# Patch embedding, rotary attention and quantised gated feed-forward over 64 images

A Trainium2 kernel in raw Bass, and a series of changes to it. Each change is traced through the code, then its result is given.

The kernel carries 64 images of 198 tokens through patch embedding, layer norm, attention with rotary queries and keys, and a quantised feed-forward part, in 99 tiles of 128 tokens. Each engine runs its own stream, and counted semaphores order every hand-over; `half_steps` and `projection_steps` lay out at which step each image's attention and each tile's projection stand. GpSimd rotates queries and keys into `qkp`, the tensor engine transposes them, the scalar engine copies them to `qkd`, and DMAs spread them over the even rows of the ring `qkT`, which holds 792 tokens in three query groups and three key groups. The vector engine takes the negated row maxima of the rounded scores; these are transposed, copied to `nmaxT` and placed in rows 31, 63, 95 and 127 of the query groups, where the key rows hold 1.0. The second score matmul therefore already subtracts the maximum before `exps`, and the weighted values are divided by `den` in `normalise`.

## The inputs

The reference program's inputs, by name, type and shape:

~~~text
x: float32 [64, 3, 224, 224]
cls_tok: float32 [1, 1, 192]
L0_tok_W_lin: float32 [192, 768]
L0_tok_b_lin: float32 [192]
L0_tok_cls_token: float32 [1, 192]
L0_attn_w_qkv: float32 [576, 192]
L0_attn_w_proj: float32 [192, 192]
L0_attn_b_proj: float32 [192]
L0_ffn_w_in: float32 [1024, 192]
L0_ffn_g_in: float32 [192]
L0_ffn_w_out: float32 [192, 512]
L0_ffn_g_out: float32 [512]
~~~

## The kernel

This version passes the check below. Parts that the changes do not touch are left out, as marked.

~~~python
from contextlib import ExitStack
import numpy as np
import concourse.bass as bass
from concourse import mybir
ALU = mybir.AluOpType
ACT = mybir.ActivationFunctionType
F32 = mybir.dt.float32
F32R = mybir.dt.float32r
BF16 = mybir.dt.bfloat16
AX = mybir.AxisListType
IMGS = 64
GRID = 14
PATCHES = GRID * GRID
TOKENS = PATCHES + 2
TT = TOKENS // 2
TILE = 128
TILES = IMGS * TOKENS // TILE
KDIM = 768
KC = KDIM // 128
D = 192
DC = D // 2
REST = D - 128
HEADS = 12
DH = D // HEADS
GROUPS = 3
PAIRS = HEADS // 2
QK = 2 * D
FF = 512
FC = FF // 128
LN_EPS = 1e-5
NORM_EPS = 1e-6
EPS_Q = 1e-5
MAGIC = 12582912.0
BANK = 512
KEEP = 4
LATE = 1
XSLOT = 3
XPLACES = XSLOT * TOKENS
TABS = 6
TAB = D + 2 * DH
TBUF = 4
FBUF = 8
FIRST_TABS = 4
HRING = 24
VSLOT = 3
VRING = 6
VHEAD = 2 * DH
VROW = HEADS * VHEAD
DENS = HEADS * TOKENS // 22
QRING = 4 * TOKENS
ORING = 8 * TILE
def first_image(i):
    return TILE * i // TOKENS
def final_image(i):
    return (TILE * i + TILE - 1) // TOKENS
def final_tile(b):
    return (TOKENS * b + TOKENS - 1) // TILE
def half_steps():
    top, turn, soft, out = [], [], [], []
    for b in range(IMGS):
        for g in range(GROUPS):
            top.append(max(top[-1] + 1 if top else 0, 2 * (final_tile(b) + 4) + 2))
        turn.append(top[-1])
        for g in range(GROUPS):
            soft.append(max(soft[-1] + 1 if soft else 0, turn[-1] + 2))
        out.append(soft[-1] + 7)
    return top, turn, soft, out
MAX_AT, NMAX_AT, EXP_AT, OUT_AT = half_steps()
def projection_steps():
    steps = []
    for i in range(TILES):
        steps.append(max(steps[-1] + 1 if steps else 0, (OUT_AT[final_image(i)] + -1) // 2))
    return steps
PROJ_AT = projection_steps()
STEPS = PROJ_AT[-1] + 9
def tile_at(s):
    return [s] if 0 <= s < TILES else []
def at(when, s):
    return [when.index(s)] if s in when else []
def token_runs(i):
    runs, p = [], 0
    while p < TILE:
        half, at = divmod((TILE * i + p) % TOKENS, TT)
        n = min(TILE - p, TT - at)
        runs.append((p, half, at, n))
        p += n
    return runs
def qk_count(i):
    return sum(16 * len(pieces(TILE * n, TILE, QRING)) for n in range(i % 2, i + 1, 2))
def beyond(i):
    return max(0, TILE * i % XPLACES + TILE - XPLACES)
def pieces(at, size, ring):
    at %= ring
    n = min(size, ring - at)
    return [(at, 0, n)] + ([(0, n, size - n)] if n < size else [])
def copies(stretches, size, ring):
    return np.cumsum([len(pieces(size * n, size, ring)) for n in range(stretches)]).tolist()
Q_COPIES = copies(TILES, TILE, QRING)
O_COPIES = copies(IMGS, TOKENS, ORING)
MARGINS = np.cumsum([beyond(i) > 2 for i in range(TILES)]).tolist()
def runs_loaded(i, ring):
    return sum(len(token_runs(n)) for n in range(i % ring, i + 1, ring))
def tab_count(i):
    return 16 * (i // TABS + 1) + (16 * (3 * len(token_runs(0)) - 1) if i % TABS == 0 else 0)
def build(nc, ins, out):
    (x_d, wlin_d, bias_d, wqkv_d, wproj_d, bproj_d, win_d, wout_d, gin_d, gout_d,
     cos_d, sin_d, ident_d, onehot_d) = ins
    out_rows = out.rearrange("a n d -> (a n) d")
    tab_d = nc.dram_tensor("joined", (2 * TOKENS, TAB), F32, kind="Internal").ap()
    rden_d = nc.dram_tensor("rden_kept", (2, 4, GROUPS * TOKENS), F32, kind="Internal").ap()
    with ExitStack() as ctx:
        def sb(name, shape, dt=F32):
            return ctx.enter_context(nc.sbuf_tensor(name, shape, dt))
        def pb(name, shape, dt=F32):
            return ctx.enter_context(nc.psum_tensor(name, shape, dt))
        def sem(name):
            return ctx.enter_context(nc.semaphore(name))
# ... lines 118 to 137 left out
        qk = sb("qk", [128, 2, QK])
        ropec = sb("ropec", [128, QK])
        ropes = sb("ropes", [128, QK])
        qkp = sb("qkp", [128, 2, QK])
        qkd = sb("qkd", [128, 2, GROUPS, TILE])
        qkT = sb("qkT", [128, 2 * GROUPS, QRING])
        qkTr = sb("qkTr", [128, 2 * GROUPS, QRING], F32R)
        nmax = sb("nmax", [TT, 2, 2, HEADS])
        nmaxT = sb("nmaxT", [HEADS, 2, TOKENS])
        vt = sb("vt", [128, VSLOT, VROW])
        vaug = sb("vaug", [TT, VRING, 2, VROW])
        prob = sb("prob", [TT, 2, HEADS, TOKENS])
        osb = sb("osb", [128, 2, GROUPS, TOKENS])
        den = sb("den", [DENS, 2, 22])
        rden = sb("rden", [DENS, 2, 22])
# ... lines 153 to 222 left out
        rope_parts = sem("rope_parts")
        rope_done = sem("rope_done")
        qkT_cleared = sem("qkT_cleared")
        qkT_ready = sem("qkT_ready")
        qkT_copied = sem("qkT_copied")
        qk_placed = [sem(f"qk_placed{p}") for p in range(2)]
        qkT_rounded = sem("qkT_rounded")
        maxin_ready = sem("maxin_ready")
        max_done = sem("max_done")
        nmaxT_ready = sem("nmaxT_ready")
        nmaxT_copied = sem("nmaxT_copied")
        nmax_placed = [sem(f"nmax_placed{p}") for p in range(2)]
        st_ready = sem("st_ready")
        exp_done = sem("exp_done")
# ... lines 237 to 275 left out
        SETUP_POOL = 2
        ATTN_LOADS = 16 * 6
        FFN_LOADS = 16 * 6
        SUM_STEP = 7
# ... lines 280 to 282 left out
        def _(sp):
            def load(b):
                if b >= XSLOT:
                    sp.wait_ge(embedded, final_tile(b - XSLOT) + 1)
                at = TOKENS * (b % XSLOT)
                sp.dma_start(xp[:, :, at + TOKENS - PATCHES:at + TOKENS], x_d[b, :, :, :])\
                    .then_inc(x_loaded[b % XSLOT], 16)
            def load_margin(i):
                if MARGINS[i] > 1:
                    sp.wait_ge(embedded, MARGINS.index(MARGINS[i] - 1) + 1)
                n = beyond(i) - (TOKENS - PATCHES)
                at = XPLACES + TOKENS - PATCHES
                sp.dma_start(xp[:, :, at:at + n], x_d[final_image(i), :, :, 0:n]).then_inc(margin_loaded, 16)
            def load_tab(i):
                if i >= TABS:
                    sp.wait_ge(rope_done, i - TABS + 1)
                at = TILE * i % TOKENS
                sp.dma_start(tab[:, i % TABS, :], tab_d[at:at + TILE, :]).then_inc(tab_loaded[i % TABS], 16)
            def load_tab_parts(i):
                for p, half, at, n in token_runs(i):
                    for lo, hi, part in ((0, D, bias_d[at:at + n, half, :]), (D, D + DH, cos_d[at:at + n, half, D:D + DH]),
                                         (D + DH, TAB, sin_d[at:at + n, half, D:D + DH])):
                        sp.dma_start(tab[p:p + n, i % TABS, lo:hi], part).then_inc(tab_loaded[i % TABS], 16)
            def prepare(i):
                if beyond(i) > TOKENS - PATCHES:
                    load_margin(i)
                if i >= FIRST_TABS:
                    load_tab(i)
                for b in range(1, IMGS - XSLOT):
                    if final_tile(b) == i - 2:
                        load(b + XSLOT)
            def place_v(i):
                sp.wait_ge(v_copied, i + 1)
                over = (TILE * (i + 1) - 1) // TOKENS - VRING
                if over >= 0:
                    sp.wait_ge(pv_ready, GROUPS * (over + 1))
                for p, half, at, n in token_runs(i):
                    b = (TILE * i + p) // TOKENS
                    sp.dma_start(vaug[at:at + n, b % VRING, half, 0:VROW], vt[p:p + n, i % VSLOT, :])\
                        .then_inc(v_placed[i % VSLOT], 16)
            def place_qk(i):
                if i == 0:
                    sp.wait_ge(qkT_cleared, 2)
                sp.wait_ge(qkT_copied, i + 1)
                over = (TILE * (i + 1) - 1 - QRING) // TOKENS
                if over >= 0:
                    sp.wait_ge(st_ready, 3 * over + 3)
                for place, lo, n in pieces(TILE * i, TILE, QRING):
                    sp.dma_start(qkT[0:128:2, :, place:place + n],
                                 qkd[:, i % 2, :, lo:lo + n]).then_inc(qk_placed[i % 2], 16)
            def place_o(b):
                sp.wait_ge(o_copied, 3 * b + 3)
                if b >= 2:
                    sp.wait_ge(rden_ready, b - 1)
                    sp.wait_ge(onT_ready, O_COPIES[b - 2])
                sp.dma_start(den[:, b % 2, :], osb[1:128:32, b % 2, :, :].rearrange("p g n -> p (g n)"))\
                    .then_inc(den_placed[b % 2], 16)
                sp.dma_start(onum[0:64, b % 2, :, :], osb[0:128:2, b % 2, 0:GROUPS:2, :]).then_inc(num_placed[b % 2], 16)
                sp.dma_start(onum[64:128, b % 2, 0, :], osb[0:128:2, b % 2, 1, :]).then_inc(num_placed[b % 2], 16)
            def keep_rden(b):
                sp.wait_ge(rden_ready, b + 1)
                if b >= 2:
                    sp.wait_ge(rec_placed[b % 2], 48 * (b // 2))
                sp.dma_start(rden_d[b % 2].rearrange("r (e n) -> (r e) n", n=22), rden[:, b % 2, :]).then_inc(rden_stored[b % 2], 16)
            def place_rec(b):
                sp.wait_ge(rden_stored[b % 2], 16 * (b // 2 + 1))
                if b == 0:
                    sp.wait_ge(filler_set, 2)
                if b >= 2:
                    sp.wait_ge(onT_ready, O_COPIES[b - 2])
                for g in range(GROUPS):
                    heads = rden_d[b % 2, :, g * TOKENS:(g + 1) * TOKENS].unsqueeze(1).broadcast_to([4, DH, TOKENS])
                    sp.dma_start(orec[64 * (g % 2):64 * (g % 2) + 64, b % 2, g // 2, :], heads).then_inc(rec_placed[b % 2], 16)
            def place_max(b):
                sp.wait_ge(nmaxT_copied, b + 1)
                place = TOKENS * b % QRING
                sp.dma_start(qkT[31:128:32, 0:GROUPS, place:place + TOKENS], nmaxT[:, b % 2, :])\
                    .then_inc(nmax_placed[b % 2], 16)
            def store(i):
                sp.wait_ge(out_ready, i + 1)
                if i >= TBUF:
                    sp.wait_ge(stored[i % TBUF], 16 * (i // TBUF))
                sp.dma_start(out_rows[TILE * i:TILE * (i + 1), :], h[:, i % HRING, :]).then_inc(stored[i % TBUF], 16)
            first = slice(TOKENS - PATCHES, TOKENS)
            sp.dma_start(xp[:, 0:KC // 2, first], x_d[0, :, 0:KC // 2, :]).then_inc(x_begun, 16)
            sp.dma_start(xp[:, KC // 2:KC, first], x_d[0, :, KC // 2:KC, :]).then_inc(x_loaded[0], 16)
            load_tab_parts(0)
            load(1)
            sp.wait_ge(tables_joined, 16 * 6)
            for i in range(1, FIRST_TABS):
                load_tab(i)
            load(2)
            load(XSLOT)
            for s in range(-1, STEPS):
                for b in at(OUT_AT, 2 * s + 5):
                    place_o(b)
                for b in at(NMAX_AT, 2 * s - 1):
                    place_max(b)
                for b in at(OUT_AT, 2 * s + 4):
                    place_o(b)
                for i in tile_at(s - 4):
# ... lines 384 to 400 left out
            for p in range(TBUF):
                sp.wait_ge(stored[p], 16 * len(range(p, TILES, TBUF)))
        @block.tensor
        def _(pe):
            last_turn = [0] * 4
            freed_by = [None] * 4
            def take(use, size, freed, count):
                k = min(range(5 - size), key=lambda n: (max(last_turn[n:n + size]), sum(last_turn[n:n + size])))
                for n in range(k, k + size):
                    if freed_by[n] is not None:
                        pe.wait_ge(*freed_by[n])
                    freed_by[n] = (freed, count) if freed else None
                    last_turn[n] = len(bank_of) + 1
                bank_of[use] = k
                return k
            def take_score(freed, count):
                if score_freed[0] is not None:
                    pe.wait_ge(*score_freed[0])
                score_freed[0] = (freed, count)
            score_freed = [None]
            def weight_sums():
                pe.wait_ge(setup_dve, 3)
                k = take("win", 1, weights_ready, 1)
                pe.matmul(turn[:, k, 0:1], ones[0:DC, :], wabs[0:DC, 0:1], start=True, stop=True).then_inc(wsum_ready, 1)
                k = take("wout", 1, weights_ready, 2)
                pe.matmul(turn[:, k, 0:1], ones[:, :], wabs[:, 1:2], start=True, stop=True).then_inc(wsum_ready, 1)
            def keep_busy(s):
                k = take(("idle", s), 1, None, 0)
                for c in range(KEEP):
                    pe.matmul(turn[:, k, 0:D], ident[:, :], wlin[:, c, :], start=True, stop=True)
            def embed(i):
# ... lines 432 to 440 left out
                k = take(("embed", i), 1, h_ready, i + 1)
                place = TILE * i % XPLACES
                for c in range(KC):
                    if i == 0 and c == KC // 2:
                        pe.wait_ge(loaded_embed, 16)
                        pe.wait_ge(x_loaded[0], 16)
                    last = pe.matmul(turn[:, k, 0:D], xp[:, c, place:place + TILE], wlin[:, c, :],
                                     start=(c == 0), stop=(c == KC - 1))
                last.then_inc(embedded, 1)
            def transpose_xn(i):
                if i == 0:
                    pe.wait_ge(loaded_attn, ATTN_LOADS)
                pe.wait_ge(xn_ready, i + 1)
                k = take(("xnT", i), 1, xT_copied, i + 1)
                for c in range(2):
                    last = pe.transpose(turn[0:DC, k, c * TILE:(c + 1) * TILE], xn[:, i % 2, c * DC:(c + 1) * DC],
                                        ident[:, :])
                last.then_inc(xnT_ready, 1)
            def project_qk(i):
                pe.wait_ge(xT_copied, i + 1)
                k = take(("qk", i), 1, qk_copied, i + 1)
                for c in range(2):
                    last = pe.matmul(turn[:, k, 0:QK], xT[:, i % 2, c, :], wqkv[:, c, 0:QK],
                                     start=(c == 0), stop=(c == 1))
                last.then_inc(qk_ready, 1)
            def transpose_qk(i):
                pe.wait_ge(rope_done, i + 1)
                k = take(("qkT", i), 1, qkT_copied, i + 1)
                for c in range(GROUPS):
                    last = pe.transpose(turn[:, k, c * TILE:(c + 1) * TILE], qkp[:, i % 2, c * 128:(c + 1) * 128],
                                        ident[:, :])
                last.then_inc(qkT_ready, 1)
            def max_scores(n):
                b, g = divmod(n, GROUPS)
                pe.wait_ge(qkT_rounded, Q_COPIES[final_tile(b)])
                take_score(max_done, n + 1)
                place = TOKENS * b % QRING
                for t in range(2):
                    for r in range(4):
                        rows = slice(32 * r, 32 * r + 31)
                        last = pe.matmul(score[0:TT, r, t * TOKENS:(t + 1) * TOKENS],
                                         qkTr[rows, g, place + t * TT:place + (t + 1) * TT],
                                         qkTr[rows, GROUPS + g, place:place + TOKENS], start=True, stop=True)
                last.then_inc(maxin_ready, 1)
            def transpose_max(b):
                pe.wait_ge(max_done, 3 * b + 3)
                k = take(("nmaxT", b), 1, nmaxT_copied, b + 1)
                for t in range(2):
                    last = pe.transpose(turn[0:HEADS, k, t * TT:(t + 1) * TT], nmax[:, b % 2, t, :], ident[0:TT, 0:TT])
                last.then_inc(nmaxT_ready, 1)
            def exp_scores(n):
                b, g = divmod(n, GROUPS)
                pe.wait_ge(nmax_placed[b % 2], 16 * (b // 2 + 1))
                take_score(exp_done, n + 1)
                place = TOKENS * b % QRING
                for t in range(2):
                    for r in range(4):
                        rows = slice(32 * r, 32 * r + 32)
                        last = pe.matmul(score[0:TT, r, t * TOKENS:(t + 1) * TOKENS],
                                         qkT[rows, GROUPS + g, place + t * TT:place + (t + 1) * TT],
                                         qkT[rows, g, place:place + TOKENS], start=True, stop=True)
                last.then_inc(st_ready, 1)
            def project_v(i):
                pe.wait_ge(xT_copied, i + 1)
                k = take(("v", i), 1, v_copied, i + 1)
                for c in range(2):
                    last = pe.matmul(turn[:, k, 0:D], xT[:, i % 2, c, :], wqkv[:, c, QK:3 * D],
                                     start=(c == 0), stop=(c == 1))
                last.then_inc(v_ready, 1)
            def weigh_values(n):
                b, g = divmod(n, GROUPS)
                pe.wait_ge(exp_done, n + 1)
                for i in range(TOKENS * b // TILE, final_tile(b) + 1):
                    pe.wait_ge(v_placed[i % VSLOT], 16 * runs_loaded(i, VSLOT))
                k = take(("pv", n), 1, o_copied, n + 1)
                for t in range(2):
# ... lines 517 to 521 left out
            def project_out(i):
                pe.wait_ge(onT_ready, O_COPIES[final_image(i)])
                k = take(("proj", i), 1, h2_ready, i + 1)
                place = TILE * i % ORING
                pe.matmul(turn[:, k, 0:D], onT[:, 0, place:place + TILE], wproj[:, 0, :], start=True, stop=False)
                pe.matmul(turn[:, k, 0:D], onT[0:REST + 1, 1, place:place + TILE], wproj[0:REST + 1, 1, :], start=False, stop=True)\
                    .then_inc(proj_ready, 1)
            def transpose_xr(i):
                if i == 0:
                    pe.wait_ge(ident_ready, 1)
                pe.wait_ge(xi_ready, i + 1)
                k = take(("xiT", i), 1, xiT_copied, i + 1)
                for c in range(2):
                    last = pe.transpose(turnb[0:DC, k, c * TILE:(c + 1) * TILE], xi[:, i % 2, c * DC:(c + 1) * DC],
                                        identb[:, :])
                last.then_inc(xiT_ready, 1)
            def ffn_in(i):
# ... lines 539 to 541 left out
                k = take(("ffin", i), 2, y_ready, i + 1)
                for half in range(2):
                    for c in range(2):
                        last = pe.matmul(turn[:, k + half, :], xiT[:, i % TBUF, c, :],
                                         winq[:, c, half * FF:(half + 1) * FF], start=(c == 0), stop=(c == 1))
                last.then_inc(ffin_ready, 1)
            def transpose_yr(i):
                pe.wait_ge(yi_ready, i + 1)
                k = take(("yiT", i), 1, yiT_copied, i + 1)
                for c in range(FC):
                    last = pe.transpose(turnb[:, k, c * TILE:(c + 1) * TILE], yi[:, i % 2, c * 128:(c + 1) * 128],
                                        identb[:, :])
                last.then_inc(yiT_ready, 1)
            def ffn_out(i):
                if i == 0:
                    pe.wait_ge(weights_ready, 4)
                pe.wait_ge(yiT_copied, i + 1)
                k = take(("ffout", i), 1, out_ready, i + 1)
                for c in range(FC):
                    last = pe.matmul(turn[:, k, 0:D], yiT[:, i % 2, c, :], woutq[:, c, :],
                                     start=(c == 0), stop=(c == FC - 1))
                last.then_inc(ffout_ready, 1)
# ... lines 564 to 606 left out
        @block.scalar
        def _(act):
            def copy_xT(i):
                act.wait_ge(xnT_ready, i + 1)
                if i >= 2:
                    act.wait_ge(qk_ready, i - 1)
                    act.wait_ge(v_ready, i - 1)
                act.activation(xT[:, i % 2, :, :], turn[0:DC, bank_of["xnT", i], 0:2 * TILE].rearrange("p (c n) -> p c n", c=2),
                               ACT.Copy).then_inc(xT_copied, 1)
            def copy_qk(i):
                act.wait_ge(qk_ready, i + 1)
                if i >= 2:
                    act.wait_ge(rope_parts, 2 * (i - 1))
                act.activation(qk[:, i % 2, :], turn[:, bank_of["qk", i], 0:QK], ACT.Copy).then_inc(qk_copied, 1)
            def copy_qkT(i):
                act.wait_ge(qkT_ready, i + 1)
                if i >= 2:
                    act.wait_ge(qk_placed[i % 2], qk_count(i - 2))
                act.activation(qkd[:, i % 2, :, :], turn[:, bank_of["qkT", i], 0:QK].rearrange("p (g n) -> p g n", g=GROUPS),
                               ACT.Copy).then_inc(qkT_copied, 1)
            def copy_maxT(b):
                act.wait_ge(nmaxT_ready, b + 1)
                if b >= 2:
                    act.wait_ge(nmax_placed[b % 2], 16 * (b // 2))
                act.activation(nmaxT[:, b % 2, :], turn[0:HEADS, bank_of["nmaxT", b], 0:TOKENS], ACT.Copy).then_inc(nmaxT_copied, 1)
            def exps(n):
                b, g = divmod(n, GROUPS)
                act.wait_ge(st_ready, n + 1)
                if b >= 1:
                    act.wait_ge(pv_ready, n - GROUPS + 1)
                act.activation(prob[:, :, 4 * g:4 * g + 4, :].rearrange("p t r n -> p r t n"),
                               score[0:TT, :, 0:2 * TOKENS].rearrange("p r (t n) -> p r t n", t=2), ACT.Exp,
                               scale=DH ** -0.5).then_inc(exp_done, 1)
            def copy_v(i):
                act.wait_ge(v_ready, i + 1)
                if i >= VSLOT:
                    act.wait_ge(v_placed[i % VSLOT], 16 * runs_loaded(i - VSLOT, VSLOT))
                act.activation(vt[:, i % VSLOT, 0:VROW:2],
                               turn[:, bank_of["v", i], 0:D], ACT.Copy).then_inc(v_copied, 1)
            def copy_o(n):
                b, g = divmod(n, GROUPS)
                act.wait_ge(pv_ready, n + 1)
                if b >= 2:
                    act.wait_ge(den_placed[b % 2], 16 * (b // 2))
                    act.wait_ge(num_placed[b % 2], 32 * (b // 2))
                act.activation(osb[:, b % 2, g, :], turn[:, bank_of["pv", n], 0:TOKENS], ACT.Copy).then_inc(o_copied, 1)
            def copy_xiT(i):
                act.wait_ge(xiT_ready, i + 1)
                if i >= TBUF:
                    act.wait_ge(ffin_ready, i - TBUF + 1)
                act.activation(xiT[:, i % TBUF, :, :], turnb[0:DC, bank_of["xiT", i], 0:2 * TILE].rearrange("p (c n) -> p c n", c=2),
                               ACT.Copy).then_inc(xiT_copied, 1)
            def tanh_gate(i):
                act.wait_ge(ffin_ready, i + 1)
                act.wait_ge(qx, 4 * i + 4)
                if i >= 2:
                    act.wait_ge(ag_ready, i - 1)
                act.activation(th[:, i % 2, :], turn[:, bank_of["ffin", i] + 1, :], ACT.Tanh, scale=fxh[:, i % TBUF:i % TBUF + 1])\
                    .then_inc(tanh_ready, 1)
            def sum_squares(i):
                act.wait_ge(y_ready, i + 1)
                if i >= 1:
                    act.wait_ge(ss_ready, i)
                act.activation(junk[:, :], y[:, i % 2, :], ACT.Square, accum_out=ss[:, i % TBUF:i % TBUF + 1])\
                    .then_inc(ss_ready, 1)
            def round_x(i):
                act.wait_ge(qx, 4 * i + 4)
                if i >= 1:
                    act.wait_ge(xi_ready, i)
                act.activation(xr[:, :], u[:, i % TBUF, :], ACT.Copy, scale=sx[:, i % TBUF:i % TBUF + 1],
                               bias=MAGIC).then_inc(xr_ready, 1)
            def even_x(i):
                act.wait_ge(xr_ready, i + 1)
                if i >= 2:
                    act.wait_ge(xiT_ready, i - 1)
                act.activation(xi[:, i % 2, :], xr[:, :], ACT.Copy, bias=-MAGIC).then_inc(xi_ready, 1)
            def even_y(i):
                act.wait_ge(yr_ready, i + 1)
                if i >= 2:
                    act.wait_ge(yiT_ready, i - 1)
                act.activation(yi[:, i % 2, :], yr[:, :], ACT.Copy, bias=-MAGIC).then_inc(yi_ready, 1)
            def round_y(i):
                act.wait_ge(qy, 4 * i + 4)
                if i >= 1:
                    act.wait_ge(yi_ready, i)
                act.activation(yr[:, :], yg[:, i % 2, :], ACT.Copy, scale=sy[:, i % TBUF:i % TBUF + 1],
                               bias=MAGIC).then_inc(yr_ready, 1)
            def copy_yiT(i):
                act.wait_ge(yiT_ready, i + 1)
                if i >= 2:
                    act.wait_ge(ffout_ready, i - 1)
                act.activation(yiT[:, i % 2, :, :], turnb[:, bank_of["yiT", i], 0:FF].rearrange("p (c n) -> p c n", c=FC),
                               ACT.Copy).then_inc(yiT_copied, 1)
# ... lines 700 to 709 left out
            def load_ffn():
                for t, d in ((win, win_d), (wout, wout_d)):
                    act.dma_start(t, d).then_inc(loaded_ffn, 16)
                for t, d in ((gin, gin_d), (gout, gout_d)):
                    act.dma_start(t[0:TT, :], d).then_inc(loaded_ffn, 16)
                    act.dma_start(t[TT:128, :], d[0:128 - TT, :]).then_inc(loaded_ffn, 16)
# ... lines 716 to 756 left out
        def _(dve):
            def sum_weights():
                dve.wait_ge(loaded_attn, ATTN_LOADS)
                dve.tensor_copy(identb[:, :], ident[:, :]).then_inc(ident_ready, 1)
                dve.wait_ge(loaded_ffn, FFN_LOADS)
                dve.tensor_reduce(wabs[0:DC, 0:1], win[:, :, :], AX.XY, ALU.add, apply_absolute_value=True)\
                    .then_inc(setup_dve, 1)
                dve.tensor_reduce(wabs[:, 1:2], wout[:, :, :], AX.XY, ALU.add, apply_absolute_value=True)\
                    .then_inc(setup_dve, 1)
            def scale_weights():
# ... lines 767 to 775 left out
                dve.wait_ge(setup_dve, 6)
                dve.tensor_scalar(win[:, :, :], win[:, :, :], wscale[0:DC, 0:1], MAGIC, ALU.mult, ALU.add)\
                    .then_inc(setup_dve, 1)
            def round_win():
                dve.wait_ge(setup_dve, 7)
                dve.tensor_scalar(win[:, :, :], win[:, :, :], MAGIC + 1.0, MAGIC - 1.0, ALU.min, ALU.max)\
                    .then_inc(setup_dve, 1)
                dve.wait_ge(setup_dve, 8)
                dve.tensor_scalar(winq[:, :, :], win[:, :, :], MAGIC, None, ALU.subtract).then_inc(weights_ready, 1)
            def round_wout():
                dve.tensor_scalar(wout[:, :, :], wout[:, :, :], wscale[:, 1:2], MAGIC, ALU.mult, ALU.add)\
                    .then_inc(setup_dve, 1)
                dve.wait_ge(setup_dve, 9)
                dve.tensor_scalar(wout[:, :, :], wout[:, :, :], MAGIC + 1.0, MAGIC - 1.0, ALU.min, ALU.max)\
                    .then_inc(setup_dve, 1)
                dve.wait_ge(setup_dve, 10)
                dve.tensor_scalar(woutq[:, :, :], wout[:, :, :], MAGIC, None, ALU.subtract).then_inc(weights_ready, 1)
            def add_bias(i):
                dve.wait_ge(embedded, i + 1)
                dve.wait_ge(tab_loaded[i % TABS], tab_count(i))
                if i >= HRING:
                    dve.wait_ge(stored[i % TBUF], 16 * ((i - HRING) // TBUF + 1))
                dve.tensor_tensor(h[:, i % HRING, :], turn[:, bank_of["embed", i], 0:D], tab[:, i % TABS, 0:D], ALU.add).then_inc(h_ready, 1)
            def stats(i, entered, st, mv, done):
                dve.wait_ge(entered, i + 1)
                dve.bn_stats(st[:, i % TBUF, :], h[:, i % HRING, :]).then_inc(done, 1)
                dve.wait_ge(done, 2 * i + 1)
                dve.bn_aggr(mv[:, i % TBUF, :], st[:, i % TBUF, :]).then_inc(done, 1)
            def row_max(n):
                b, g = divmod(n, GROUPS)
                dve.wait_ge(maxin_ready, n + 1)
                if b >= 2:
                    dve.wait_ge(nmaxT_ready, b - 1)
                dve.tensor_reduce(nmax[:, b % 2, :, g:HEADS:GROUPS].rearrange("p t r -> p r t"),
                                  score[0:TT, :, 0:2 * TOKENS].rearrange("p r (t n) -> p r t n", t=2),
                                  AX.X, ALU.max, negate=True).then_inc(max_done, 1)
            def invert(b):
                dve.wait_ge(den_placed[b % 2], 16 * (b // 2 + 1))
                if b >= 2:
                    dve.wait_ge(rden_stored[b % 2], 16 * (b // 2))
                dve.reciprocal(rden[:, b % 2, :], den[:, b % 2, :]).then_inc(rden_ready, 1)
            def normalise(b):
                dve.wait_ge(num_placed[b % 2], 32 * (b // 2 + 1))
                dve.wait_ge(rec_placed[b % 2], 48 * (b // 2 + 1))
                over = (TOKENS * (b + 1) - 1 - ORING) // TILE
                if over >= 0:
                    dve.wait_ge(proj_ready, over + 1)
                for place, lo, n in pieces(TOKENS * b, TOKENS, ORING):
                    dve.tensor_tensor(onT[:, :, place:place + n], onum[:, b % 2, :, lo:lo + n], orec[:, b % 2, :, lo:lo + n],
                                      ALU.mult).then_inc(onT_ready, 1)
            def residual(i):
                dve.wait_ge(proj_ready, i + 1)
                dve.tensor_tensor(h[:, i % HRING, :], turn[:, bank_of["proj", i], 0:D], h[:, i % HRING, :], ALU.add).then_inc(h2_ready, 1)
            def gain_x(i):
                dve.wait_ge(stats2, 2 * i + 2)
                if i >= TBUF:
                    dve.wait_ge(xr_ready, i - TBUF + 1)
# ... lines 833 to 838 left out
            def quant_scalars(i, chain, top, norm, a, r, scale, step, unit):
                c = slice(i % TBUF, i % TBUF + 1)
                dve.tensor_scalar(a[:, c], top[:, c], norm[:, c], EPS_Q, ALU.mult, ALU.max).then_inc(chain, 1)
                dve.wait_ge(chain, 4 * i + 1)
                dve.reciprocal(r[:, c], a[:, c]).then_inc(chain, 1)
                e = i % step.shape[1]
                dve.tensor_scalar(step[:, e:e + 1], a[:, c], unit, 1.0 / 127.0, ALU.mult, ALU.mult).then_inc(chain, 1)
                dve.wait_ge(chain, 4 * i + 2)
                dve.tensor_scalar(scale[:, c], norm[:, c], r[:, c], 127.0, ALU.mult, ALU.mult).then_inc(chain, 1)
            def quant_x(i):
                dve.wait_ge(amax_ready, i + 1)
                dve.wait_ge(norm2, 2 * i + 2)
                if i >= TBUF:
                    dve.wait_ge(norm3, 5 * (i - TBUF) + 1)
                quant_scalars(i, qx, amax, rstd2, ax, rx, sx, fxh, wstep[:, 0:1])
            def gated(i):
                dve.wait_ge(tanh_ready, i + 1)
                dve.scalar_tensor_tensor(out=ag[:, i % 2, :], in0=th[:, i % 2, :], scalar=1.0, in1=turn[:, bank_of["ffin", i] + 1, :],
                                         op0=ALU.add, op1=ALU.mult).then_inc(ag_ready, 1)
                dve.wait_ge(ag_ready, i + 1)
                if i >= 2:
# ... lines 860 to 862 left out
            def max_y(i):
                dve.wait_ge(yg_ready, i + 1)
                dve.tensor_reduce(amaxy[:, i % TBUF:i % TBUF + 1], yg[:, i % 2, :], AX.X, ALU.max,
                                  apply_absolute_value=True).then_inc(amaxy_ready, 1)
            def quant_y(i):
                dve.wait_ge(amaxy_ready, i + 1)
                dve.wait_ge(norm3, 5 * i + 5)
                quant_scalars(i, qy, amaxy, kap3, ay, ry, sy, fy, wstep[:, 1:2])
            def finish(i):
                dve.wait_ge(ffout_ready, i + 1)
                dve.wait_ge(qy, 4 * i + 4)
                dve.scalar_tensor_tensor(out=h[:, i % HRING, :], in0=turn[:, bank_of["ffout", i], 0:D],
                                         scalar=fy[:, i % FBUF:i % FBUF + 1], in1=h[:, i % HRING, :],
                                         op0=ALU.mult, op1=ALU.add).then_inc(out_ready, 1)
            for k in range(XSLOT + 1):
                dve.memset(xp[:, :, TOKENS * k:TOKENS * k + TOKENS - PATCHES], 0.0).then_inc(x_zeroed, 1)
            dve.memset(ones[:, :], 1.0).then_inc(setup_dve, 1)
            dve.memset(onum[64:128, :, 1, :], 1.0).then_inc(filler_set, 1)
            dve.memset(orec[64:128, :, 1, :], 1.0).then_inc(filler_set, 1)
            dve.memset(qkT[:, 0:GROUPS, :], 0.0).then_inc(qkT_cleared, 1)
            dve.memset(qkT[:, GROUPS:2 * GROUPS, :], 1.0).then_inc(qkT_cleared, 1)
            for s in range(-1, STEPS):
                if s == SUM_STEP:
# ... lines 886 to 925 left out
        def _(pool):
# ... lines 927 to 929 left out
            def norm_x(i):
                c = slice(i % TBUF, i % TBUF + 1)
                pool.wait_ge(stats1, 2 * i + 2)
                pool.tensor_scalar(ve1[:, c], mv1[:, i % TBUF, 1:2], LN_EPS, None, ALU.add).then_inc(norm1, 1)
                pool.tensor_scalar(nm1[:, c], mv1[:, i % TBUF, 0:1], -1.0, None, ALU.mult).then_inc(norm1, 1)
                pool.wait_ge(norm1, 3 * i + 2)
                pool.tensor_tensor(rstd1[:, c], ve1[:, c], mhalf[:, :], ALU.pow).then_inc(norm1, 1)
                pool.wait_ge(norm1, 3 * i + 3)
                if i >= 2:
                    pool.wait_ge(xnT_ready, i - 1)
                pool.tensor_scalar(xn[:, i % 2, :], h[:, i % HRING, :], nm1[:, c], rstd1[:, c], ALU.add, ALU.mult)\
                    .then_inc(xn_ready, 1)
            def rotate(i):
                pool.wait_ge(qk_copied, i + 1)
                pool.wait_ge(tab_loaded[i % TABS], tab_count(i))
                if i >= 1:
                    pool.wait_ge(rope_done, i)
                shape = [128, 2 * HEADS, DH // 2, 2]
                cos, sin = (tab[:, i % TABS, D + k * DH:D + (k + 1) * DH].rearrange("p (e f) -> p e f", f=2).unsqueeze(1).broadcast_to(shape)
                            for k in range(2))
                src = qk[:, i % 2, :].rearrange("p (h e f) -> p h e f", e=DH // 2, f=2)
                pool.tensor_tensor(ropec[:, :].rearrange("p (h e f) -> p h e f", e=DH // 2, f=2), src, cos, ALU.mult)\
                    .then_inc(rope_parts, 1)
                pool.tensor_tensor(ropes[:, :].rearrange("p (h e f) -> p h e f", e=DH // 2, f=2), src[:, :, :, ::-1],
                                   sin, ALU.mult).then_inc(rope_parts, 1)
                pool.wait_ge(rope_parts, 2 * i + 2)
                if i >= 2:
                    pool.wait_ge(qkT_ready, i - 1)
                pool.tensor_tensor(qkp[:, i % 2, :].rearrange("p (c d h) -> p h c d", c=GROUPS, h=2),
                                   *(r[:, :].rearrange("p (h c d) -> p h c d", c=GROUPS, h=2) for r in (ropec, ropes)),
                                   ALU.add).then_inc(rope_done, 1)
            def round_qkT(i):
                pool.wait_ge(qk_placed[i % 2], qk_count(i))
                over = (TILE * (i + 1) - 1 - QRING) // TOKENS
                if over >= 0:
                    pool.wait_ge(maxin_ready, 3 * over + 3)
                for place, _, n in pieces(TILE * i, TILE, QRING):
                    pool.tensor_copy(qkTr[:, :, place:place + n], qkT[:, :, place:place + n]).then_inc(qkT_rounded, 1)
            def norm_factor(i):
                c = slice(i % TBUF, i % TBUF + 1)
                pool.wait_ge(stats2, 2 * i + 2)
                pool.tensor_scalar(ve2[:, c], mv2[:, i % TBUF, 1:2], 1.0 + NORM_EPS, LN_EPS * NORM_EPS,
                                   ALU.mult, ALU.add).then_inc(norm2, 1)
                pool.wait_ge(norm2, 2 * i + 1)
                pool.tensor_tensor(rstd2[:, c], ve2[:, c], mhalf[:, :], ALU.pow).then_inc(norm2, 1)
            def gain_y(i):
                pool.wait_ge(y_ready, i + 1)
                if i >= 2:
                    pool.wait_ge(yr_ready, i - 1)
                pool.tensor_tensor(yg[:, i % 2, :], y[:, i % 2, :], gout[:, :], ALU.mult).then_inc(yg_ready, 1)
            def norm_y(i):
                c = slice(i % TBUF, i % TBUF + 1)
                pool.wait_ge(qx, 4 * i + 4)
                pool.tensor_scalar(kap[:, c], fxh[:, c], fxh[:, c], 2.0, ALU.mult, ALU.mult).then_inc(norm3, 1)
# ... lines 984 to 986 left out
                pool.wait_ge(norm3, 5 * i + 2)
                pool.tensor_scalar(vmean[:, c], vsq[:, c], 1.0 / FF, NORM_EPS, ALU.mult, ALU.add).then_inc(norm3, 1)
                pool.wait_ge(norm3, 5 * i + 3)
                pool.tensor_tensor(vpow[:, c], vmean[:, c], mhalf[:, :], ALU.pow).then_inc(norm3, 1)
# ... lines 991 to 1005 left out
def rope_tables():
    inv = (np.float32(1.0) / np.float32(10000.0) ** (np.arange(0, DH, 2, dtype=np.float32) / np.float32(DH)))
    freq = np.arange(TOKENS, dtype=np.float32)[:, None] * inv.astype(np.float32)[None, :]
    freq = np.repeat(freq, 2, axis=-1)
    cos, sin = np.cos(freq), np.sin(freq)
    sin = sin * np.tile(np.array([-1.0, 1.0], np.float32), DH // 2)
    scale = np.float32(DH ** -0.5)
    both = [np.concatenate([np.tile(a * scale, (1, HEADS)), np.tile(a, (1, HEADS))], axis=1) for a in (cos, sin)]
    return [np.ascontiguousarray(a.reshape(2, TT, QK).transpose(1, 0, 2), np.float32) for a in both]
def kernel(x, cls_tok, L0_tok_W_lin, L0_tok_b_lin, L0_tok_cls_token, L0_attn_w_qkv, L0_attn_w_proj,
           L0_attn_b_proj, L0_ffn_w_in, L0_ffn_g_in, L0_ffn_w_out, L0_ffn_g_out):
# ... lines 1017 to 1024 left out
    def chunks(w, rows):
        wt = np.asarray(w).T
        return wt.reshape(wt.shape[0] // rows, rows, wt.shape[1]).transpose(1, 0, 2)
    def row(v):
        return np.broadcast_to(np.asarray(v), (TT, v.shape[-1]))
    cos, sin = rope_tables()
    onehot = np.zeros((128, PAIRS, TT), np.float32)
# ... lines 1032 to 1051 left out
    ins = [nc.dram_tensor(k, v.shape, F32, kind="ExternalInput").ap() for k, v in arrays.items()]
    out = nc.dram_tensor("out", (IMGS, TOKENS, D), F32, kind="ExternalOutput").ap()
    build(nc, ins, out)
    r = run_bass_kernel_spmd(nc, [arrays], core_ids=[0])
    return r.results[0]["out"]
~~~

## The check

Each version is built for the chip and then run in the instruction-level simulator with its race detector on. The run must end, and the outputs must be finite and agree with the reference within bounds. A version can fail by a data race (a PSUM bank conflict among them), a semaphore race, a deadlock, NaN or inf, wrong values, a read of memory that it has not written, or a refusal by the build. The simulator fills memory that was never written with NaN and refuses most reads of bytes that still belong to an earlier tile.

## Change 1, to the kernel above

~~~diff
--- before.py
+++ after.py
@@ -86,7 +86,7 @@
         p += n
     return runs
 def qk_count(i):
-    return sum(16 * len(pieces(TILE * n, TILE, QRING)) for n in range(i % 2, i + 1, 2))
+    return sum(32 * len(pieces(TILE * n, TILE, QRING)) for n in range(i % 2, i + 1, 2))
 def beyond(i):
     return max(0, TILE * i % XPLACES + TILE - XPLACES)
 def pieces(at, size, ring):
@@ -328,8 +328,9 @@
                 if over >= 0:
                     sp.wait_ge(st_ready, 3 * over + 3)
                 for place, lo, n in pieces(TILE * i, TILE, QRING):
-                    sp.dma_start(qkT[0:128:2, :, place:place + n],
-                                 qkd[:, i % 2, :, lo:lo + n]).then_inc(qk_placed[i % 2], 16)
+                    for half in range(2):
+                        sp.dma_start(qkT[0:128:2, half:2 * GROUPS:2, place:place + n],
+                                     qkd[64 * half:64 * half + 64, i % 2, :, lo:lo + n]).then_inc(qk_placed[i % 2], 16)
             def place_o(b):
                 sp.wait_ge(o_copied, 3 * b + 3)
                 if b >= 2:
@@ -356,8 +357,9 @@
             def place_max(b):
                 sp.wait_ge(nmaxT_copied, b + 1)
                 place = TOKENS * b % QRING
-                sp.dma_start(qkT[31:128:32, 0:GROUPS, place:place + TOKENS], nmaxT[:, b % 2, :])\
-                    .then_inc(nmax_placed[b % 2], 16)
+                for g in range(GROUPS):
+                    sp.dma_start(qkT[31:128:32, g, place:place + TOKENS], nmaxT[4 * g:4 * g + 4, b % 2, :])\
+                        .then_inc(nmax_placed[b % 2], 16)
             def store(i):
                 sp.wait_ge(out_ready, i + 1)
                 if i >= TBUF:
@@ -490,7 +492,7 @@
                 last.then_inc(nmaxT_ready, 1)
             def exp_scores(n):
                 b, g = divmod(n, GROUPS)
-                pe.wait_ge(nmax_placed[b % 2], 16 * (b // 2 + 1))
+                pe.wait_ge(nmax_placed[b % 2], 16 * GROUPS * (b // 2 + 1))
                 take_score(exp_done, n + 1)
                 place = TOKENS * b % QRING
                 for t in range(2):
@@ -627,7 +629,7 @@
             def copy_maxT(b):
                 act.wait_ge(nmaxT_ready, b + 1)
                 if b >= 2:
-                    act.wait_ge(nmax_placed[b % 2], 16 * (b // 2))
+                    act.wait_ge(nmax_placed[b % 2], 16 * GROUPS * (b // 2))
                 act.activation(nmaxT[:, b % 2, :], turn[0:HEADS, bank_of["nmaxT", b], 0:TOKENS], ACT.Copy).then_inc(nmaxT_copied, 1)
             def exps(n):
                 b, g = divmod(n, GROUPS)
@@ -806,7 +808,7 @@
                 dve.wait_ge(maxin_ready, n + 1)
                 if b >= 2:
                     dve.wait_ge(nmaxT_ready, b - 1)
-                dve.tensor_reduce(nmax[:, b % 2, :, g:HEADS:GROUPS].rearrange("p t r -> p r t"),
+                dve.tensor_reduce(nmax[:, b % 2, :, 4 * g:4 * g + 4].rearrange("p t r -> p r t"),
                                   score[0:TT, :, 0:2 * TOKENS].rearrange("p r (t n) -> p r t n", t=2),
                                   AX.X, ALU.max, negate=True).then_inc(max_done, 1)
             def invert(b):
~~~

The change splits each `place_qk` copy into two by halves of `qkd` partitions, splits `place_max` by group, raises the matching counts, and makes `row_max` store heads group by group. Two things are to be checked: whether the column order that `rotate` gives `qkp` puts each query and key block in its group of `qkT`, and whether every wait on `qk_placed` and `nmax_placed` counts all copies.

`rotate` writes `qkp` through the view `"p (c d h) -> p h c d"`: column 128c + 2d + h holds dimension d of block c, a query for h = 0 and a key for h = 1. After `transpose_qk`, the partitions of `qkd` therefore alternate query and key. The new copies take partition 64·half + j of group c to row 2j of `qkT` group half + 2c.

Rows 0 to 30 of group 0 thus receive dimensions 0 to 7 of head 0's query and key in turn. Group 3 (half 1, c 1) receives the same of head 6. `max_scores` and `exp_scores` multiply group 0 by group 3, so they form q0·q6 + k0·k6 over 8 dimensions where q0·k0 over 16 belongs.

The counts hold: two copies of 16 per piece match the 32 in `qk_count`, and three of 16 per image match `16 * GROUPS` in `exp_scores` and `copy_maxT`. `row_max` fills columns 4g to 4g + 3, the rows that copy g reads. Nothing races and the maxima fit these scores, but the attention weights are those of other products, so the output is wrong.

Verdict: it gives wrong values.

Result: the version gave wrong values.

~~~text
output 0 (64, 198, 192): relative error 2.728e-01 (under 2e-2 is asked for); farthest at (49, 99, 112): 0.6931089162826538 for -0.6207777857780457
~~~

## Change 2, to the kernel above

~~~diff
--- before.py
+++ after.py
@@ -86,7 +86,7 @@
         p += n
     return runs
 def qk_count(i):
-    return sum(16 * len(pieces(TILE * n, TILE, QRING)) for n in range(i % 2, i + 1, 2))
+    return sum(32 * len(pieces(TILE * n, TILE, QRING)) for n in range(i % 2, i + 1, 2))
 def beyond(i):
     return max(0, TILE * i % XPLACES + TILE - XPLACES)
 def pieces(at, size, ring):
@@ -328,8 +328,9 @@
                 if over >= 0:
                     sp.wait_ge(st_ready, 3 * over + 3)
                 for place, lo, n in pieces(TILE * i, TILE, QRING):
-                    sp.dma_start(qkT[0:128:2, :, place:place + n],
-                                 qkd[:, i % 2, :, lo:lo + n]).then_inc(qk_placed[i % 2], 16)
+                    for half in range(2):
+                        sp.dma_start(qkT[0:128:2, half:2 * GROUPS:2, place:place + n],
+                                     qkd[64 * half:64 * half + 64, i % 2, :, lo:lo + n]).then_inc(qk_placed[i % 2], 16)
             def place_o(b):
                 sp.wait_ge(o_copied, 3 * b + 3)
                 if b >= 2:
@@ -356,8 +357,9 @@
             def place_max(b):
                 sp.wait_ge(nmaxT_copied, b + 1)
                 place = TOKENS * b % QRING
-                sp.dma_start(qkT[31:128:32, 0:GROUPS, place:place + TOKENS], nmaxT[:, b % 2, :])\
-                    .then_inc(nmax_placed[b % 2], 16)
+                for g in range(GROUPS):
+                    sp.dma_start(qkT[31:128:32, g, place:place + TOKENS], nmaxT[4 * g:4 * g + 4, b % 2, :])\
+                        .then_inc(nmax_placed[b % 2], 16)
             def store(i):
                 sp.wait_ge(out_ready, i + 1)
                 if i >= TBUF:
@@ -490,7 +492,7 @@
                 last.then_inc(nmaxT_ready, 1)
             def exp_scores(n):
                 b, g = divmod(n, GROUPS)
-                pe.wait_ge(nmax_placed[b % 2], 16 * (b // 2 + 1))
+                pe.wait_ge(nmax_placed[b % 2], 16 * GROUPS * (b // 2 + 1))
                 take_score(exp_done, n + 1)
                 place = TOKENS * b % QRING
                 for t in range(2):
@@ -806,7 +808,7 @@
                 dve.wait_ge(maxin_ready, n + 1)
                 if b >= 2:
                     dve.wait_ge(nmaxT_ready, b - 1)
-                dve.tensor_reduce(nmax[:, b % 2, :, g:HEADS:GROUPS].rearrange("p t r -> p r t"),
+                dve.tensor_reduce(nmax[:, b % 2, :, 4 * g:4 * g + 4].rearrange("p t r -> p r t"),
                                   score[0:TT, :, 0:2 * TOKENS].rearrange("p r (t n) -> p r t n", t=2),
                                   AX.X, ALU.max, negate=True).then_inc(max_done, 1)
             def invert(b):
@@ -955,9 +957,7 @@
                 pool.wait_ge(rope_parts, 2 * i + 2)
                 if i >= 2:
                     pool.wait_ge(qkT_ready, i - 1)
-                pool.tensor_tensor(qkp[:, i % 2, :].rearrange("p (c d h) -> p h c d", c=GROUPS, h=2),
-                                   *(r[:, :].rearrange("p (h c d) -> p h c d", c=GROUPS, h=2) for r in (ropec, ropes)),
-                                   ALU.add).then_inc(rope_done, 1)
+                pool.tensor_tensor(qkp[:, i % 2, :], ropec[:, :], ropes[:, :], ALU.add).then_inc(rope_done, 1)
             def round_qkT(i):
                 pool.wait_ge(qk_placed[i % 2], qk_count(i))
                 over = (TILE * (i + 1) - 1 - QRING) // TOKENS
~~~

The change splits the copies of `place_qk` and `place_max`, adjusts `qk_count` and the `exp_scores` wait, stores `nmax` group by group, and has `rotate` write `qkp` in plain order. Two things are to be checked: whether `copy_maxT` overwrites a slot of `nmaxT` only after all its copies have read it, and whether queries and keys reach the `qkT` groups that the score matmuls read.

`place_max` adds 48 per image, while `copy_maxT(b)` waits for only `16 * (b // 2)`. Ahead of that it waits for `nmaxT_ready` at b + 1, from `transpose_max(b)`. In `half_steps`, `top` rises by at least 1 per entry, so `NMAX_AT[b]` is at least `NMAX_AT[b-2]` + 6. The first `EXP_AT` entry of image b − 2 is `NMAX_AT[b-2]` + 2, four half steps or more earlier.

That `exp_scores` starts by waiting for 48·(b // 2), which is every copy of this parity through image b − 2. The Trainium skill's TensorE page has matmuls, transposes among them, complete in program order. `nmaxT_ready` at b + 1 thus means that the slot has been read; the low count has nothing left to order.

`qkp` now keeps plain order: 64-column blocks 0 to 2 are queries, 3 to 5 keys. Partition 64·half + j of chunk c is column j of block 2c + half and lands on row 2j of group half + 2c, the same number. Group g meets `GROUPS + g`, head r on rows 32r to 32r + 30. Columns 4g to 4g + 3 of `nmax` reach group g.

Verdict: it passes the check.

Result: the version passed the check.

## Change 3, on top of change 2

~~~diff
--- before.py
+++ after.py
@@ -629,7 +629,7 @@
             def copy_maxT(b):
                 act.wait_ge(nmaxT_ready, b + 1)
                 if b >= 2:
-                    act.wait_ge(nmax_placed[b % 2], 16 * (b // 2))
+                    act.wait_ge(nmax_placed[b % 2], 16 * GROUPS * (b // 2))
                 act.activation(nmaxT[:, b % 2, :], turn[0:HEADS, bank_of["nmaxT", b], 0:TOKENS], ACT.Copy).then_inc(nmaxT_copied, 1)
             def exps(n):
                 b, g = divmod(n, GROUPS)
~~~

The change multiplies by `GROUPS` the count of `nmax_placed` for which `copy_maxT` waits before it reuses a slot of `nmaxT`. Two things are to be checked: whether the new count equals the increments that `place_max` makes for all earlier images of the same parity, and whether those copies can all complete without anything the scalar engine issues after this wait.

`place_max` issues `GROUPS` = 3 copies per image, each adding 16 to `nmax_placed[b % 2]`. Before image b, b // 2 images share its parity, so their total is 48·(b // 2), which is exactly `16 * GROUPS * (b // 2)`. The copies of image b cannot inflate it: `place_max(b)` waits for `nmaxT_copied` at b + 1, which this very `copy_maxT(b)` posts. The wait passes only when all three copies of image b − 2 have read the slot.

Those copies wait for `nmaxT_copied` at b − 1, posted by `copy_maxT(b - 2)`, and no wait stands between the three. `copy_maxT(b)` reaches the changed line only after `nmaxT_ready` is b + 1. `half_steps` sets the first `exp_scores` of image b − 2 at `NMAX_AT[b-2]` + 2, at least four half steps ahead of `NMAX_AT[b]`.

That `exp_scores` has itself waited for 48·(b // 2), and the Trainium skill's TensorE page has matmuls complete in program order. The count is therefore already reached when the scalar engine arrives, and nothing that it issues later is needed.

Verdict: it passes the check.

Result: the version passed the check.

## Change 4, to the kernel above

~~~diff
--- before.py
+++ after.py
@@ -328,8 +328,9 @@
                 if over >= 0:
                     sp.wait_ge(st_ready, 3 * over + 3)
                 for place, lo, n in pieces(TILE * i, TILE, QRING):
-                    sp.dma_start(qkT[0:128:2, :, place:place + n],
-                                 qkd[:, i % 2, :, lo:lo + n]).then_inc(qk_placed[i % 2], 16)
+                    for half in range(2):
+                        sp.dma_start(qkT[0:128:2, half:2 * GROUPS:2, place:place + n],
+                                     qkd[64 * half:64 * half + 64, i % 2, :, lo:lo + n]).then_inc(qk_placed[i % 2], 16)
             def place_o(b):
                 sp.wait_ge(o_copied, 3 * b + 3)
                 if b >= 2:
~~~

The change replaces each copy in `place_qk` by two, each taking 64 partitions of `qkd` to every second group of `qkT`, with both incrementing `qk_placed`. Two things are to be checked: whether the counts from `qk_count` make `copy_qkT` and `round_qkT` wait for both copies of every piece, and whether the order of `qkp` from `rotate` brings each query and key block to its group of `qkT`.

Tile 0 lies in one piece, since `pieces(0, 128, 792)` does not wrap. `place_qk(0)` now issues two copies for it, half 0 into groups 0, 2 and 4, half 1 into groups 1, 3 and 5. Each adds 16 to `qk_placed[0]`, 32 in all. `qk_count` still sums 16 per piece, so `qk_count(0)` is 16. `round_qkT(0)` waits for that 16 and then reads all six groups; `copy_qkT(2)` waits for the same 16 before it rewrites the slot of `qkd`.

No wait separates the two copies. The Trainium skill's DMA page says that DMAs in flight on one semaphore can fill each other's count. Either copy can satisfy the wait while the other half still holds the 0.0 and 1.0 of the memsets: a semaphore race, harmful on a chip too.

The second place is also broken. `rotate` puts query and key in alternate columns of `qkp`, so 64 adjacent partitions of `qkd` mix both in one group. That shows only in scores, and `max_scores(0)` needs `qkT_rounded` at 2, after the racing wait.

Verdict: it fails with a semaphore race.

Result: the version failed with a semaphore race.

~~~text
SemaphoreRace: Pool (I-25389) waits for semaphore $139 qk_placed0 >= 16, which can be met by SP (I-72) (incremented it to 16) and also by SP (I-73) (incremented it to 32): on hardware the wait may pass after either.
~~~
